# A change to a kernel

A Trainium2 kernel in raw Bass. Each change is traced through the code before it is run; then its result is given, and at the end why.

## The inputs

From the reference program:

~~~python
kernel_name = 'mk_gnn_resnorm_d2_gnn_r32_3b1dcd'
~~~

The reference program's inputs, by name, type and shape:

~~~text
x: float32 [50000, 256]
src: int32 [50000]
dst: int32 [50000]
edge_attr_128: float32 [50000, 128]
L0_gnn_W_edge: float32 [128, 256]
L0_gnn_b_edge: float32 [256]
L0_gnn_W1: float32 [256, 256]
L0_gnn_b1: float32 [256]
L0_gnn_W2: float32 [256, 256]
L0_gnn_b2: float32 [256]
L0_gnn_eps: float32 []
L0_gnn_gamma: float32 [256]
L0_gnn_beta: float32 [256]
L1_gnn_W1: float32 [256, 256]
L1_gnn_b1: float32 [256]
L1_gnn_W2: float32 [256, 256]
L1_gnn_b2: float32 [256]
L1_gnn_W3: float32 [256, 256]
L1_gnn_b3: float32 [256]
~~~

## The kernel

This version passes the check below. Parts that the changes do not touch are left out, as marked.

~~~python
from contextlib import ExitStack
import concourse.bass as bass
from concourse import mybir
P = 128
D = 256
N = 50000
E = 50000
DE = 128
PAIR = 2 * P
NP = -(-N // PAIR)
NT = 2 * NP
NPAD = NP * PAIR
QUAD = 2 * PAIR
# ... lines 14 to 17 left out
BLOCKS = 5
LAST_ROWS = 96
TABLE_STEPS = 6
GROUP_TILES = 16
DEG_STEPS = 6
FIRST = 3
SLOTS = BLOCKS * P
EPAD = NPAD + SLOTS
TAIL = N - (NP - 1) * PAIR
# ... lines 27 to 48 left out
SPLIT = ("w_edge", "w1", "g1", "g2", "g3")
class Pair:
    def __init__(self, group, place):
        self.group = group
        self.q = group * GROUP + place
        self.turn, self.slot = group * (GROUP // RING) + place // RING, place % RING
        self.quad, self.quad_slot = group * QUAD_RING + place // 2, place // 2
# ... lines 56 to 62 stand in the diff
        return self.q + 1 - back
    def has(self, back):
        return not isinstance(self.q, int) or self.q >= back
    def landed(self, dmas):
        return (self.turn + 1) * (16 * dmas)
    def group_landed(self, dmas):
        return (self.group + 1) * (16 * dmas)
# ... lines 70 to 90 left out
def columns_of(dram, q):
    return dram[bass.ds(q, 1)].rearrange("o p h n -> p (o h) n")
def rows_of(dram, q):
    return dram[bass.ds(q * PAIR, PAIR), :].rearrange("(j p) d -> p j d", p=P)
class Memory:
    def __init__(self, nc, stack):
        self.nc, self.stack = nc, stack
    def sb(self, name, shape, dt=F32):
        return self.stack.enter_context(self.nc.sbuf_tensor(name, shape, dt))
    def ps(self, name, shape=(P, 2, D)):
        return self.stack.enter_context(self.nc.psum_tensor(name, list(shape), F32))
    def sem(self, name):
        return self.stack.enter_context(self.nc.semaphore(name))
def constants(nc, keep, dram):
    c = keep
    with ExitStack() as stack:
# ... lines 107 to 110 left out
        iota_i = m.sb("iota_i", [P, QUAD], I32)
# ... lines 112 to 125 left out
        with nc.Block() as block:
# ... lines 127 to 138 left out
            def _(act):
                for k, name in enumerate(("gb1", "gb2", "gb3")):
# ... lines 141 to 151 left out
            def _(pool):
# ... lines 153 to 155 left out
                nc.gpsimd.iota(iota_i[:], pattern=[[1, QUAD]], base=0, channel_multiplier=0).then_inc(pool_done, 1)
                nc.gpsimd.iota(row_i[:], pattern=[[0, 1]], base=0, channel_multiplier=1).then_inc(pool_done, 1)
                nc.gpsimd.iota(base_i[:], pattern=[[QUAD, TABLE_QUADS], [0, BLOCKS]], base=0, channel_multiplier=0)\
# ... lines 159 to 165 left out
            def _(dve):
                for s in range(QUAD_RING):
                    nc.vector.memset(c["rows"][:, s], 0.0)
# ... lines 169 to 178 left out
                nc.vector.tensor_copy(c["iota32"][:], iota_i[:])
# ... lines 180 to 191 left out
                nc.vector.tensor_scalar(row_hi[:], c["b_edge2"][0:2, :].bitcast(F32), row[0:2, 0:1], None, ALU.mult)\
# ... lines 193 to 196 left out
                nc.vector.tensor_scalar(third[:], row[:], 2.0, None, ALU.is_equal).then_inc(dve_done, 1)
# ... lines 198 to 202 left out
                nc.vector.tensor_scalar(layer_low[:], layer_lo[:], third[:, 0:1], None, ALU.mult).then_inc(dve_done, 1)
                dve.wait_ge(dve_done, len(SPLIT) + 10)
                nc.vector.scalar_tensor_tensor(out=c["bias_row"][0:3].rearrange("p k d -> p (k d)"),
                                               in0=layer_hi[:].bitcast(F32), scalar=others[:, 0:1], in1=layer_low[:],
                                               op0=ALU.mult, op1=ALU.add)
def search(nc, keep, dram):
    c = keep
    COLS = NT
# ... lines 211 to 214 left out
    with ExitStack() as stack:
        m = Memory(nc, stack)
        dst_i = m.sb("dst_i", [P, COLS + 2], I32)
        rows = m.sb("dst_rows", [P, COLS + 3])
# ... lines 219 to 230 left out
        before = m.sb("before", [P, LIMITS])
# ... lines 232 to 234 left out
        found = m.ps("found", [P, LIMITS, 512])
# ... lines 236 to 240 left out
        with nc.Block() as block:
# ... lines 242 to 249 left out
            def _(pool):
                nc.gpsimd.iota(limit_i[:], pattern=[[HALF, 8 * (NQ + 1)]], base=0, channel_multiplier=0)\
                    .then_inc(pool_done, 1)
                nc.gpsimd.iota(own_limit_i[:, 0:1], pattern=[[0, 1]], base=0, channel_multiplier=QUAD)
                nc.gpsimd.iota(own_limit_i[:, 1:4], pattern=[[P, 3]], base=HALF, channel_multiplier=QUAD)
                nc.gpsimd.iota(own_limit_i[:, 4:7], pattern=[[P, 3]], base=2 * P, channel_multiplier=QUAD)\
# ... lines 256 to 259 left out
            def _(dve):
                nc.vector.memset(rows[:, COLS + 2:COLS + 3], 1.0)
# ... lines 262 to 265 left out
                for k, most in enumerate((P, 2 * P, 3 * P, 4 * P, 4 * P + LAST_ROWS)):
                    nc.vector.memset(bound[:, k:k + 1], float(most))
                for k, least in enumerate((2 * P, P)):
                    nc.vector.memset(bound[:, 5 + k:6 + k], float(least))
                nc.vector.tensor_copy(rows[:, COLS + 1:COLS + 2], row_start_i[:]).then_inc(chain, 1)
                dve.wait_ge(c["rows_in"], 16 * 10)
                nc.vector.tensor_copy(rows[:, 0:COLS + 1], dst_i[:, 0:COLS + 1]).then_inc(chain, 1)
                dve.wait_ge(chain, 3)
                nc.vector.tensor_scalar(upto[:], limit[:], rows[:, COLS:COLS + 1], None, ALU.is_le).then_inc(chain, 1)
                dve.wait_ge(chain, 4)
                nc.vector.scalar_tensor_tensor(out=chosen[:], in0=limit[:], scalar=rows[:, 0:1], in1=upto[:],
                                               op0=ALU.is_gt, op1=ALU.mult).then_inc(chain, 1)
                nc.vector.tensor_tensor(falls[:], rows[:, 0:COLS], rows[:, 1:COLS + 1], ALU.is_gt).then_inc(chain, 1)
                dve.wait_ge(chain, 6)
                nc.vector.tensor_reduce(broken[:, 7:8], falls[:], AX.X, ALU.add).then_inc(chain, 1)
# ... lines 281 to 285 left out
                nc.vector.tensor_reduce(count[0:NQ], less[0:NQ], AX.X, ALU.add).then_inc(chain, 1)
                dve.wait_ge(chain, 9)
                nc.vector.tensor_tensor(partly[0:NQ], count[0:NQ], found[0:NQ, :, COLS + 2], ALU.mult)\
                    .then_inc(chain, 1)
                dve.wait_ge(chain, 10)
                nc.vector.tensor_tensor(before[0:NQ], partly[0:NQ], found[0:NQ, :, COLS + 1], ALU.add)\
# ... lines 292 to 301 left out
                nc.vector.tensor_reduce(nbroken[:], broken[:], AX.X, ALU.add).then_inc(chain, 1)
# ... lines 303 to 305 left out
                nc.vector.tensor_scalar(c["fast"][:], broken_sum, 0.0, None, ALU.is_equal).then_inc(chain, 1)
                dve.wait_ge(chain, 15)
                nc.vector.tensor_copy(c["fast_i"][:], c["fast"][:])
                nc.vector.tensor_scalar(c["eps1"][:, 0:1], c["eps"][:], 1.0, None, ALU.add)
                nc.vector.tensor_scalar(c["self_w"][:], c["eps"][:], c["fast"][:, 0:1], 1.0, ALU.mult, ALU.add)
            @block.tensor
            def _(pe):
                pe.wait_ge(chain, 5)
                for t, eighth in enumerate(EIGHTHS):
                    nc.tensor.matmul(found[0:NQ, t, 0:COLS + 3],
                                     chosen[:, eighth:eighth + 8 * NQ - 7:8],
                                     rows[:], start=True, stop=True).then_inc(looked, 1)
# ... lines 318 to 322 left out
class Quad:
    def __init__(self, group, place):
        self.group, self.place = group, place
        self.q = group * QUAD_RING + place
        self.slot, self.turn, self.b = place, group, place % 2
        self.twos = group * (QUAD_RING // 2) + place // 2
    def done(self, per=1):
        return (self.q + 1) * per
    def before(self, back):
        return self.q + 1 - back
    def has(self, back):
        return not isinstance(self.q, int) or self.q >= back
    def landed(self, dmas):
        return (self.turn + 1) * (16 * dmas)
    def tile(self, j):
        return bass.ds(self.q * 4 + j, 1)
# ... lines 339 to 353 left out
def quad_rows(dram, q):
    return dram[bass.ds(q * QUAD, QUAD), :].rearrange("(j p) d -> p j d", p=P)
def quad_block(dram, q):
    return dram[bass.ds(q, 1)].rearrange("o p j d -> p (o j) d")
def tile_columns(cols, j):
    return cols[:, j * P:(j + 1) * P]
def load_quad(sp, fast, out, source, base, quad, landed, slot_free):
    for ran, rows in ((1, source), (0, base)):
        with sp.If(fast == ran):
            if quad.has(QUAD_RING):
                sp.wait_ge(slot_free, quad.before(QUAD_RING))
            sp.dma_start(out, quad_rows(rows, quad.q)).then_inc(landed, 16)
def load_root_rows(sp, c, dram, quad, landed):
    sp.dma_start(c["root_row"][0:3, quad.slot].bitcast(F32), dram["root_rows"][:, bass.ds(quad.q * QUAD, QUAD)])\
        .then_inc(landed, 16)
def gather_quads(nc, pool, c, source, gathered, rows_free, per, tables=None, beside=None):
    bound = pool.to_reg(NPAD - 1)
    for quad in range(NQ):
        slot = quad % QUAD_RING
# ... lines 373 to 376 left out
        for b in range(BLOCKS):
            n = LAST_ROWS if b == BLOCKS - 1 else P
            pool.indirect_dma_start(out=c["rows"][0:n, slot, b], out_offset=None, in_=source[:, :],
                                    in_offset=bass.IndirectOffsetOnAxis(ap=c["node"][0:n, quad, b:b + 1], axis=0),
# ... lines 381 to 385 left out
SPAN = [(0, 256), (64, 320), (192, 512), (256, 512), (384, 512)]
def select_columns(nc, c, quad, select, blocks=range(BLOCKS)):
    for b in blocks:
        first, end = SPAN[b]
        last = nc.vector.tensor_scalar(select[:, b, 0:end - first], c["iota32"][:, first:end],
                                       c["place"][:, bass.ds(quad.q, 1), b], None, ALU.is_equal)
    return last
def sum_columns(nc, c, pe, quad, out, own, rows_hi, rows_lo, select, rows_ready):
    b, s = quad.b, quad.slot
    for h in range(2):
        for j in range(4):
            nc.tensor.matmul(tile_columns(out[:, h], j), own[:, s, j, h * P:(h + 1) * P], c["ident"][:],
                             start=j == 0, stop=False, is_transpose=True, skip_group_check=True)
    pe.wait_ge(rows_ready, quad.done())
    for k, (first, end) in enumerate(SPAN):
        for h in range(2):
            for rows in (rows_hi, rows_lo):
                last = nc.tensor.matmul(out[:, h, first:end], rows[:, b, k, h * P:(h + 1) * P],
                                        select[:, b, k, 0:end - first], start=False,
                                        stop=k == BLOCKS - 1 and rows is rows_lo, skip_group_check=True)
    return last
def dense_nodes(nc, c, quad, out, parts, weight, layer=None):
    for j in range(4):
        if layer is not None:
            nc.tensor.matmul(out[:, j], c["root_row"][:, quad.slot, j * P:(j + 1) * P], c["bias_row"][:, layer],
                             start=True, stop=False)
        terms = [(h, a, w) for h in range(2) for a, w in products(parts, weight)]
        for n, (h, a, w) in enumerate(terms):
# ... lines 414 to 440 stand in the diff
        return [(parts[0], weight[0])]
    (hi, lo), (w_hi, w_lo) = parts, weight
    return [(hi, w_hi), (lo, w_hi), (hi, w_lo)]
def dense_cols(nc, out, parts, weight):
    terms = [(h, a, w) for h in range(2) for a, w in products(parts, weight)]
    for m in range(2):
        for n, (h, a, w) in enumerate(terms):
# ... lines 448 to 450 left out
def load_own(sp, fast, out, source, base, pair, landed, slot_free):
    for ran, rows in ((1, source), (0, base)):
        with sp.If(fast == ran):
            if pair.has(GROUP):
                sp.wait_ge(slot_free, pair.before(GROUP))
            sp.dma_start(out, columns_of(rows, pair.q)).then_inc(landed, 16)
def general_sum(nc, keep, dram, number, source, gin):
# ... lines 458 to 465 left out
    with ExitStack() as stack:
# ... lines 467 to 475 left out
        earlier = m.sb(name + "earlier", [P, P])
        count = m.sb(name + "count", [P, 1])
        first = m.sb(name + "first", [P, 1])
# ... lines 479 to 485 left out
        rows = c["rows"][:, 0, 0]
        current = c["rows"][:, 0, 1]
        if gin:
# ... lines 489 to 498 left out
            hist_ps = m.ps("gen_hist_ps", [P, NT])
            hist_steps = m.sem("gen_hist_steps")
            hist_done = m.sem("gen_hist_done")
            flip_ps = m.ps("gen_flip_ps", [P, 2, PAIR])
            flip_in, flip_turned, flip_copied, flip_out = (
                m.sem("gen_flip_" + n) for n in ("in", "turned", "copied", "out"))
        dst_ps = m.ps(name + "dst_ps", [P, P])
        edge_ps = m.ps(name + "edge_ps", [P, D])
        sum_ps = m.ps(name + "sum_ps", [P, D])
        with nc.Block() as block:
            @block.sync
            def _(sp):
                fast = sp.value_load(c["fast_i"][0:1, 0:1], min_val=0, max_val=1)
                with sp.If(fast == 0):
# ... lines 513 to 516 left out
                    def load_block(e):
                        sp.dma_start(ids[:], dram["edges"][bass.ds(e * P, P), :]).then_inc(block_in, 16)
                        if gin:
                            sp.dma_start(attr[:], dram["attr_t"][:, bass.ds(e * P, P)]).then_inc(block_in, 16)
# ... lines 521 to 541 left out
            def _(pool):
                bound = pool.to_reg(NPAD - 1)
                fast = pool.value_load(c["fast_i"][0:1, 0:1], min_val=0, max_val=1)
                def carry():
                    nc.gpsimd.tensor_tensor(c["spare"][:, 2:3], c["ln_eps"][:], c["ln_eps"][:], ALU.add)\
                        .then_inc(carried, 1)
                with pool.If(fast == 0):
                    carry()
                    with pool.Fori(0, NT) as e:
# ... lines 551 to 554 left out
                        pool.indirect_dma_start(out=rows, out_offset=None, in_=source[:, :],
                                                in_offset=bass.IndirectOffsetOnAxis(ap=src[:, 0:1], axis=0),
# ... lines 557 to 560 left out
                        pool.indirect_dma_start(out=current, out_offset=None, in_=base[:, :],
                                                in_offset=bass.IndirectOffsetOnAxis(ap=index[:, 0:1], axis=0),
# ... lines 563 to 566 left out
                        pool.indirect_dma_start(out=base[:, :], in_=total[:], in_offset=None,
                                                out_offset=bass.IndirectOffsetOnAxis(ap=index[:, 0:1], axis=0),
                                                bounds_check=bound, oob_is_err=False).then_inc(scattered, 16)
            @block.vector
            def _(dve):
                fast = dve.value_load(c["fast_i"][0:1, 0:1], min_val=0, max_val=1)
                with dve.If(fast == 0):
                    with dve.Fori(0, NP) as q:
                        dve.wait_ge(copy_in, (q + (done_pairs + 1)) * 16)
                        factor = c["eps1"][:, 0:1] if gin else c["eps1"][:, 1:2]
                        nc.vector.tensor_scalar(own_out[:], own[:], factor, None, ALU.mult).then_inc(scaled, 1)
                    with dve.Fori(0, NT) as e:
# ... lines 579 to 583 left out
                        nc.vector.tensor_scalar(dst_cols[:], c["ones"][:], dst[:, 0:1], None, ALU.mult)\
                            .then_inc(ids_steps, 1)
                        if gin:
# ... lines 587 to 590 left out
                            nc.vector.tensor_scalar(node_i[:], ids[:, 1:2], QUAD - 1, None, ALU.bitwise_and)\
# ... lines 592 to 599 left out
                            nc.vector.scalar_tensor_tensor(out=hi[:], in0=quad_of[:], scalar=4.0, in1=tile_of[:],
                                                           op0=ALU.mult, op1=ALU.add).then_inc(hist_steps, 1)
                            dve.wait_ge(hist_steps, e * 11 + 8)
                            nc.vector.tensor_scalar(hot_hi[:], c["iota16"][:], hi[:, 0:1], None, ALU.is_equal)\
                                .then_inc(hist_steps, 1)
                            nc.vector.tensor_scalar(hot_lo[:], c["iota16"][:, 0:P], lo[:, 0:1], None, ALU.is_equal)\
                                .then_inc(hist_steps, 1)
                            dve.wait_ge(hist_done, e + 1)
                            nc.vector.tensor_tensor(c["hist"][:, 0:NT], c["hist"][:, 0:NT], hist_ps[:], ALU.add)\
                                .then_inc(hist_steps, 1)
                        dve.wait_ge(turned, turn)
                        nc.vector.tensor_scalar(same[:], dst_ps[:], dst[:, 0:1], None, ALU.is_equal)\
                            .then_inc(index_steps, 1)
                        dve.wait_ge(index_steps, turn * 6 - 5)
                        nc.vector.tensor_tensor(earlier[:], same[:], c["below"][:], ALU.mult).then_inc(index_steps, 1)
                        dve.wait_ge(index_steps, turn * 6 - 4)
                        nc.vector.tensor_reduce(count[:], earlier[:], AX.X, ALU.add).then_inc(index_steps, 1)
                        dve.wait_ge(index_steps, turn * 6 - 3)
                        nc.vector.tensor_scalar(first[:], count[:], 0.0, None, ALU.is_equal).then_inc(index_steps, 1)
                        dve.wait_ge(index_steps, turn * 6 - 2)
                        nc.vector.scalar_tensor_tensor(out=index_f[:], in0=dst[:], scalar=float(-NO_ROW),
                                                       in1=first[:], op0=ALU.add, op1=ALU.mult)\
                            .then_inc(index_steps, 1)
                        dve.wait_ge(index_steps, turn * 6 - 1)
                        nc.vector.tensor_scalar(index[:], index_f[:], float(NO_ROW), None, ALU.add)\
                            .then_inc(index_steps, 1)
                        dve.wait_ge(gathered, turn * 32)
                        if gin:
                            dve.wait_ge(edge_done, e + 1)
                            nc.vector.tensor_tensor(msg0[:], edge_ps[:], rows, ALU.add).then_inc(msg_steps, 1)
                            dve.wait_ge(msg_steps, e * 2 + 1)
                            nc.vector.tensor_tensor(msg1[:], msg0[:], c["b_edge"][:], ALU.add).then_inc(msg_steps, 1)
                            dve.wait_ge(msg_steps, e * 2 + 2)
                            nc.vector.tensor_scalar(msg[:], msg1[:], 0.0, None, ALU.max).then_inc(msg_ready, 1)
                        else:
                            nc.vector.tensor_copy(msg[:], rows).then_inc(msg_ready, 1)
                        dve.wait_ge(summed, turn)
                        nc.vector.tensor_tensor(total[:], sum_ps[:], current, ALU.add).then_inc(added, 1)
# ... lines 638 to 667 left out
def gin_pass(nc, keep, dram):
    c = keep
    with ExitStack() as stack:
        m = Memory(nc, stack)
        attr = m.sb("attr", [P, GROUP, FIRST * P])
        own = m.sb("own", [P, GROUP, 2, D])
        attr_hi = m.sb("attr_hi", [P, 2, FIRST * P], F32R)
        attr_lo = m.sb("attr_lo", [P, 2, FIRST * P], F32R)
# ... lines 676 to 689 stand in the diff
        low = m.sb("low", [P, GROUP_QUADS, BLOCKS])
        valid = m.sb("valid", [P, GROUP_QUADS, BLOCKS])
        node = m.sb("node", [P, GROUP_QUADS, BLOCKS])
        after = m.sb("place_after", [P, GROUP_QUADS, BLOCKS])
        windows_in = m.sem("windows_in")
        windows_next = m.sem("windows_next")
        table_steps = m.sem("table_steps")
# ... lines 697 to 699 left out
        names = ("attr_rounded attr_split edge_done select_done rows_added msg_rounded "
                 "msg_split biased agg_done h0_done h0_rounded h0_split h1_done h1_ready h2_done h2_ready stats_done")
        (attr_rounded, attr_split, edge_done, select_done, rows_added, msg_rounded,
         msg_split, biased, agg_done, h0_done, h0_rounded, h0_split, h1_done, h1_ready, h2_done, h2_ready,
         stats_done) = (m.sem("gin_" + n) for n in names.split())
        LANDED = 16 * GROUP_QUADS
        def load_windows(eng, number, landed):
            for k in range(GROUP_QUADS):
                q = number * GROUP_QUADS + k
                start = eng.value_load(c["starts"][0:1, bass.ds(q, 1)], min_val=0, max_val=E)
                eng.dma_start(c["window"][:, bass.ds(q, 1)].rearrange("p o b t -> p (o b) t"),
                              dram["edges"][bass.ds(start, SLOTS), :].rearrange("(b p) t -> p b t", p=P))\
                   .then_inc(landed, 16)
        with nc.Block() as block:
            @block.sync
            def _(sp):
# ... lines 716 to 720 left out
                def step(at):
                    if pair := at(0):
                        s = pair.slot
                        start = sp.value_load(c["starts"][0:1, bass.ds(pair.quad, 1)], min_val=0, max_val=E)
                        load_own(sp, fast, own[:, pair.place], dram["x_t"], dram["base_t"], pair, loaded[pair.place], h0_done)
                        sp.dma_start(attr[:, pair.place, 0:pair.new * P],
                                     dram["attr_t"][:, bass.ds(start + pair.blocks[0] * P, pair.new * P)])\
                            .then_inc(loaded[pair.place], 16)
                    if pair := at(13):
                        sp.wait_ge(h2_ready, pair.done())
                        sp.dma_start(dram["h2"][bass.ds(pair.quad, 1), :, pair.odd].rearrange("o p c n -> p (o c) n"),
# ... lines 732 to 737 left out
            def _(pool):
                def split_attr(q):
                    columns = (FIRST if q % 2 == 0 else BLOCKS - FIRST) * P
# ... lines 741 to 747 left out
                for q in range(2 * NQ - 4, NP):
                    split_attr(q)
            @block.tensor
            def _(pe):
                for b in range(2):
                    for k in range(0, 4, 2):
                        last = nc.tensor.matmul(edge_ps[:, b, k:k + 2].rearrange("p k d -> p (k d)"), c["ones"][:],
# ... lines 755 to 767 stand in the diff
                        pe.wait_ge(biased, pair.done())
                        terms = products([attr_hi[:, b], attr_lo[:, b]], [c["w_edge_hi"], c["w_edge_lo"]])
                        for k in range(pair.new):
                            for n, (a, w) in enumerate(terms):
                                last = nc.tensor.matmul(edge_ps[:, b, k], a[:, k * P:(k + 1) * P], w[:],
                                                        start=False, stop=n == len(terms) - 1,
                                                        skip_group_check=True)
# ... lines 775 to 778 left out
                        if pair.has(1):
                            pe.wait_ge(h1_ready, pair.before(1))
                        dense_cols(nc, h1t_ps, [h0t_hi[:, b], h0t_lo[:, b]], [c["w1_hi"], c["w1_lo"]])\
                            .then_inc(h1_done, 1)
                    if pair := at(11):
                        b = pair.slot % 2
                        pe.wait_ge(h1_ready, pair.done())
                        if pair.has(1):
# ... lines 787 to 792 stand in the diff
                load_windows(act, 1, windows_next)
                act.wait_ge(c["rows_in"], 16 * 11)
                def step(at):
                    if pair := at(10):
                        b = pair.slot % 2
                        act.wait_ge(h1_done, pair.done())
                        if pair.has(2):
# ... lines 800 to 814 left out
                    if pair := at(8):
                        b = pair.slot % 2
                        act.wait_ge(h0_done, pair.done())
# ... lines 818 to 820 left out
                    if pair := at(2):
                        b = pair.slot % 2
                        act.wait_ge(loaded[pair.place], pair.group_landed(2))
                        if pair.has(2):
                            act.wait_ge(edge_done, pair.before(2))
                        nc.scalar.copy(attr_hi[:, b, 0:pair.new * P], attr[:, pair.place, 0:pair.new * P]).then_inc(attr_rounded, 1)
                    if pair := at(2):
                        b = pair.slot % 2
                        if pair.has(2):
                            act.wait_ge(rows_added, pair.before(2))
                        nc.scalar.copy(edge_ps[:, b, 0:pair.new], c["b_edge"][:].rearrange("p (o d) -> p o d", o=1)
                                       .broadcast_to([P, pair.new, D])).then_inc(biased, 1)
                    if pair := at(5):
# ... lines 834 to 841 stand in the diff
            def _(dve):
                def table(number):
                    quads = bass.ds(number * GROUP_QUADS, GROUP_QUADS)
                    if isinstance(number, int) and number == 1:
                        dve.wait_ge(windows_next, LANDED)
                    elif isinstance(number, int) and number == 0:
                        dve.wait_ge(windows_in, LANDED)
# ... lines 849 to 853 left out
                    nc.vector.tensor_scalar(low[:], raw_place[:], 0.0, c["fast"][:, 0:1], ALU.is_ge, ALU.mult)\
                        .then_inc(table_steps, 1)
                    dve.wait_ge(table_steps, number * TABLE_STEPS + 2)
                    nc.vector.scalar_tensor_tensor(out=valid[:], in0=raw_place[:], scalar=float(QUAD), in1=low[:],
                                                   op0=ALU.is_lt, op1=ALU.mult).then_inc(table_steps, 1)
                    dve.wait_ge(table_steps, number * TABLE_STEPS + 3)
                    nc.vector.scalar_tensor_tensor(out=node[:], in0=c["window"][:, quads, :, 0],
                                                   scalar=float(-NO_ROW), in1=valid[:],
                                                   op0=ALU.add, op1=ALU.mult)
                    nc.vector.scalar_tensor_tensor(out=after[:], in0=raw_place[:], scalar=1.0, in1=valid[:],
                                                   op0=ALU.add, op1=ALU.mult).then_inc(table_steps, 1)
                    dve.wait_ge(table_steps, number * TABLE_STEPS + 4)
                    nc.vector.tensor_scalar(c["node"][:, quads, :], node[:], float(NO_ROW), None, ALU.add)\
                        .then_inc(table_steps, 1)
                    nc.vector.tensor_scalar(c["place"][:, quads, :], after[:], -1.0, None, ALU.add)\
# ... lines 869 to 872 left out
                    if not isinstance(number, int) or number + 1 < TABLE_GROUPS:
                        table(number + 1)
                def step(at):
                    if pair := at(7):
                        b, s = pair.slot % 2, pair.slot
                        dve.wait_ge(agg_done, pair.done())
                        dve.wait_ge(loaded[pair.place], pair.group_landed(2))
# ... lines 880 to 886 stand in the diff
                        dve.wait_ge(gathered[pair.quad_slot], pair.rows_landed())
                        if pair.has(2):
                            dve.wait_ge(msg_rounded, pair.before(2))
                            dve.wait_ge(msg_split, pair.before(2))
                        nc.vector.tensor_tensor(raw[:, b, 0:pair.new], edge_ps[:, b, 0:pair.new],
                                                c["rows"][:, pair.quad_slot, slice(*pair.blocks)], ALU.add)\
                            .then_inc(rows_added, 1)
                    if pair := at(5):
                        b, s = pair.slot % 2, pair.slot
                        if pair.has(2):
                            dve.wait_ge(agg_done, pair.before(2))
                        select_matrices(nc, c, pair, select[:, b]).then_inc(select_done, 1)
# ... lines 899 to 905 left out
                    if pair := at(13):
                        dve.wait_ge(h2_ready, pair.done())
                        nodes = TAIL if pair.last() else PAIR
                        for h in range(2):
                            last = nc.vector.bn_stats(c["bn_stats"][:, h, bass.ds(pair.q, 1), :],
                                                      h2t[:, pair.slot, h, 0:nodes])
                        last.then_inc(stats_done, 1)
                    if pair := at(5):
                        b = pair.slot % 2
                        half, blocks = pair.quad_slot % 2, slice(*pair.blocks)
                        dve.wait_ge(msg_rounded, pair.done())
                        nc.vector.scalar_tensor_tensor(out=msg_lo[:, half, blocks], in0=raw[:, b, 0:pair.new],
                                                       scalar=0.0, in1=msg_hi[:, half, blocks].bitcast(F32), op0=ALU.max, op1=ALU.subtract)\
                            .then_inc(msg_split, 1)
                pipeline(dve, step, begin)
def norm_pass(nc, keep, dram):
# ... lines 922 to 924 left out
    with ExitStack() as stack:
        m = Memory(nc, stack)
        h2t = m.sb("h2t_in", [P, QUAD_RING, 2, 2, PAIR])
        own = m.sb("x_sb", [P, QUAD_RING, 4, D])
        zt = m.sb("zt", [P, 2, 2, QUAD])
# ... lines 930 to 954 left out
        deg_ps = m.ps("deg_ps", [P, 512])
        row_ps = m.ps("root_row_ps", [P, 4, P])
        z_ps = m.ps("z_ps", (P, 2, 4, D))
# ... lines 958 to 964 left out
        with nc.Block() as block:
            @block.sync
            def _(sp):
                def step(at):
                    if quad := at(0):
# ... lines 970 to 973 left out
                        sp.dma_start(h2t[:, s].rearrange("p o c n -> p (o c n)"),
                                     dram["h2"][bass.ds(quad.q, 1)].rearrange("q p o c n -> p (q o c n)"))\
# ... lines 976 to 982 left out
                for r, part in enumerate((row_hi, row_lo, row_hi)):
# ... lines 984 to 989 left out
            def _(pool):
                pool.wait_ge(split_done, 5)
                for quad in range(NQ):
                    if quad >= 2:
                        pool.wait_ge(counted, quad - 1)
                    for b in range(BLOCKS):
                        last = nc.gpsimd.tensor_scalar(hot_node[:, quad % 2, b], c["iota16"][:, 0:P],
                                                       node_in_tile[:, quad, b:b + 1], None, ALU.is_equal)
                    last.then_inc(hot_done, 1)
            @block.scalar
            def _(act):
# ... lines 1001 to 1003 left out
                def step(at):
                    if (quad := at(5)) and quad.place == 0:
                        act.wait_ge(deg_steps, quad.group * DEG_STEPS + 1)
                        nc.scalar.activation(root[:], c["deg"][:, bass.ds(quad.group * GROUP_TILES, GROUP_TILES)],
# ... lines 1008 to 1036 left out
            def _(pe):
                pe.wait_ge(split_done, 6)
                def step(at):
                    if quad := at(0):
                        first = quad.place * 4
                        pe.wait_ge(hot_done, quad.done())
                        if quad.place == 0 and quad.has(QUAD_RING):
                            pe.wait_ge(deg_steps, quad.group * DEG_STEPS - (DEG_STEPS - 1))
                        for b in range(BLOCKS):
                            last = nc.tensor.matmul(deg_ps[:, first:first + 4], hot_node[:, quad.b, b],
                                                    hot_tile[:, bass.ds(quad.q, 1), b].rearrange("p o t -> p (o t)"),
# ... lines 1048 to 1066 left out
            def _(dve):
                for h in range(2):
                    nc.vector.bn_aggr(bn_mv[:, h], c["bn_stats"][:, h].rearrange("p a b -> p (a b)")).then_inc(bn_steps, 1)
                nc.vector.tensor_copy(place_i[:], c["place"][:, 0:NQ]).then_inc(split_done, 1)
# ... lines 1071 to 1075 left out
                nc.vector.tensor_tensor(c["bn_a"][:], c["gamma"][:], bn_rs[:], ALU.mult).then_inc(bn_steps, 1)
                nc.vector.tensor_scalar(tile_i[:], place_i[:], 7, None, ALU.arith_shift_right).then_inc(split_done, 1)
                dve.wait_ge(bn_steps, 5)
                nc.vector.tensor_tensor(bn_ma[:], bn_mv[:, :, 0], c["bn_a"][:], ALU.mult).then_inc(bn_steps, 1)
# ... lines 1080 to 1086 left out
                nc.vector.tensor_tensor(hot_tile[:].rearrange("p q b t -> p (q b) t"),
                                        tile_of[:].rearrange("p q (b o) -> p (q b) o", o=1).broadcast_to([P, slots, 4]),
                                        c["iota32"][:, 0:4].rearrange("p (o t) -> p o t", o=1)
                                        .broadcast_to([P, slots, 4]), ALU.is_equal).then_inc(split_done, 1)
                def degree(quad):
                    here = quad.group * DEG_STEPS
                    tiles = bass.ds(quad.group * GROUP_TILES, GROUP_TILES)
                    dve.wait_ge(rooted, quad.group + 1)
                    nc.vector.reciprocal(shrunk[:], root[:]).then_inc(deg_steps, 1)
                    nc.vector.reciprocal(c["dinv2"][:, tiles], c["deg"][:, tiles])
                    dve.wait_ge(deg_steps, here + 2)
                    nc.vector.tensor_tensor(ratio[:], shrunk[:], c["deg"][:, tiles], ALU.mult).then_inc(deg_steps, 1)
                    dve.wait_ge(deg_steps, here + 3)
                    nc.vector.tensor_tensor(twice[:], ratio[:], root[:], ALU.add).then_inc(deg_steps, 1)
                    dve.wait_ge(deg_steps, here + 4)
                    nc.vector.tensor_scalar(c["root"][:, tiles], twice[:], 0.5, None, ALU.mult).then_inc(deg_steps, 1)
                    dve.wait_ge(deg_steps, here + 5)
                    nc.vector.reciprocal(c["dinv"][:, tiles], c["root"][:, tiles]).then_inc(deg_steps, 1)
                def step(at):
                    if (quad := at(5)) and quad.place == 0:
# ... lines 1107 to 1111 left out
                    if quad := at(3):
# ... lines 1113 to 1117 left out
                        nc.vector.tensor_tensor(res[:, s], z_ps[:, b], own[:, s], ALU.add).then_inc(res_added, 1)
                    if quad := at(5):
# ... lines 1120 to 1124 left out
                        nc.vector.tensor_tensor(factor[:, b], rs[:, b], c["dinv"][:, bass.ds(quad.q * 4, 4)], ALU.mult)\
# ... lines 1126 to 1132 left out
                    if quad := at(5):
                        b = quad.b
                        dve.wait_ge(scale_ready, quad.done(3) - 1)
                        nc.vector.scalar_tensor_tensor(out=shift[:, b], in0=mv[:, b, :, 0], scalar=-1.0,
                                                       in1=factor[:, b], op0=ALU.mult, op1=ALU.mult)\
# ... lines 1138 to 1147 left out
                    if (quad := at(4)) and quad.place == 0:
                        tiles = bass.ds(quad.group * GROUP_TILES, GROUP_TILES)
                        whole = not isinstance(quad.group, int) or (quad.group + 1) * GROUP_QUADS <= NQ
                        dve.wait_ge(counted, (quad.group + 1) * GROUP_QUADS if whole else NQ)
                        nc.vector.tensor_tensor(c["deg"][:, tiles], deg_ps[:, 0:GROUP_TILES], c["hist"][:, tiles],
                                                ALU.add).then_inc(deg_steps, 1)
# ... lines 1154 to 1157 left out
def gcn_pass(nc, keep, dram, name, source, target, turn, bias, weight):
    c = keep
    with ExitStack() as stack:
# ... lines 1161 to 1164 left out
        select = m.sb(name + "select", [P, 2, BLOCKS, 320], F32R)
        agg_hi = m.sb(name + "agg_hi", [P, 2, 2, QUAD], F32R)
        agg_lo = m.sb(name + "agg_lo", [P, 2, 2, QUAD], F32R)
        h = m.sb(name + "h", [P, QUAD_RING, 4, D])
        agg_ps = m.ps(name + "agg_ps", (P, 2, 2, QUAD))
        h_ps = m.ps(name + "h_ps", (P, 2, 4, D))
# ... lines 1171 to 1173 left out
        rows_rounded, rows_ready, agg_done, agg_rounded, agg_split, biased, dense_done, h_ready = (
            m.sem(name + n) for n in ("rows_rounded rows_ready agg_done agg_rounded agg_split "
                                      "biased dense_done h_ready").split())
        with nc.Block() as block:
# ... lines 1178 to 1193 left out
            def _(pe):
# ... lines 1195 to 1199 left out
                def step(at):
# ... lines 1201 to 1206 left out
                    if quad := at(2):
# ... lines 1208 to 1211 left out
                        sum_columns(nc, c, pe, quad, agg_ps[:, b], own, rows_hi, rows_lo, select, rows_ready)\
                            .then_inc(agg_done, 1)
                quad_pipeline(pe, step)
            @block.vector
            def _(dve):
                def step(at):
# ... lines 1218 to 1222 left out
                    if quad := at(1):
                        b, s = quad.b, quad.slot
                        if quad.has(2):
                            dve.wait_ge(agg_done, quad.before(2))
# ... lines 1227 to 1229 left out
                            last = nc.vector.tensor_tensor(rows_lo[:, b, k], c["rows"][:, s, k],
                                                           rows_hi[:, b, k].bitcast(F32), ALU.subtract)
# ... lines 1232 to 1234 left out
            def _(act):
                act.wait_ge(c["rows_in"], 16 * turn)
                def step(at):
# ... lines 1238 to 1244 left out
                    if quad := at(3):
                        b = quad.b
                        act.wait_ge(agg_done, quad.done())
                        if quad.has(2):
                            act.wait_ge(dense_done, quad.before(2))
                        nc.scalar.copy(agg_hi[:, b], agg_ps[:, b]).then_inc(agg_rounded, 1)
                    if quad := at(1):
                        b, s = quad.b, quad.slot
                        act.wait_ge(gathered[s], quad.landed(BLOCKS))
                        if quad.has(2):
                            act.wait_ge(agg_done, quad.before(2))
                        nc.scalar.copy(rows_hi[:, b], c["rows"][:, s]).then_inc(rows_rounded, 1)
# ... lines 1257 to 1266 left out
def last_pass(nc, keep, dram, source, layer, weight):
    c = keep
    with ExitStack() as stack:
# ... lines 1270 to 1274 left out
        select = m.sb("fin_select", [P, 2, BLOCKS, 320], F32R)
# ... lines 1276 to 1287 left out
        agg_ps = m.ps("fin_agg_ps", (P, 2, 2, QUAD))
# ... lines 1289 to 1298 left out
        with nc.Block() as block:
# ... lines 1300 to 1321 left out
            def _(pe):
                def step(at):
# ... lines 1324 to 1331 left out
                    if quad := at(2):
# ... lines 1333 to 1336 left out
                        sum_columns(nc, c, pe, quad, agg_ps[:, b], own, rows_hi, rows_lo, select, rows_ready)\
                            .then_inc(agg_done, 1)
                quad_pipeline(pe, step)
            @block.vector
            def _(dve):
                def step(at):
# ... lines 1343 to 1348 left out
                    if quad := at(1):
                        if quad.has(2):
                            dve.wait_ge(agg_done, quad.before(2))
                        select_columns(nc, c, quad, select[:, quad.b])
                    if quad := at(7):
                        b = quad.b
                        dve.wait_ge(shift_ready, quad.done(2) - 1)
                        nc.vector.tensor_tensor(shift[:, b], less_mean[:, b], rs[:, b], ALU.mult).then_inc(shift_ready, 1)
# ... lines 1357 to 1393 left out
                            last = nc.vector.tensor_tensor(rows_lo[:, b, k], c["rows"][:, s, k],
                                                           rows_hi[:, b, k].bitcast(F32), ALU.subtract)
# ... lines 1396 to 1398 left out
            def _(act):
                def step(at):
# ... lines 1401 to 1404 left out
                    if quad := at(3):
                        b = quad.b
                        act.wait_ge(agg_done, quad.done())
                        if quad.has(2):
                            act.wait_ge(dense_done, quad.before(2))
                        nc.scalar.copy(agg_hi[:, b], agg_ps[:, b]).then_inc(agg_rounded, 1)
# ... lines 1411 to 1420 left out
                    if quad := at(1):
                        b, s = quad.b, quad.slot
                        act.wait_ge(gathered[s], quad.landed(BLOCKS))
                        if quad.has(2):
                            act.wait_ge(agg_done, quad.before(2))
                        nc.scalar.copy(rows_hi[:, b], c["rows"][:, s]).then_inc(rows_rounded, 1)
# ... lines 1427 to 1458 left out
            "rows": m.sb("rows", [P, QUAD_RING, BLOCKS, D]),
# ... lines 1460 to 1467 left out
            "place": m.sb("place", [P, TABLE_QUADS, BLOCKS]),
# ... lines 1469 to 1499 left out
    def padded(a, rows, fill=0):
# ... lines 1501 to 1521 left out
~~~

## The check

Each version is built for the chip and then run in the instruction-level simulator with its race detector on. The run must end, and the outputs must be finite and agree with the reference within bounds. A version can fail by a data race, a semaphore race, a deadlock, NaN or inf, wrong values, a read of memory that it has not written, or a refusal by the build. The simulator fills memory that was never written with NaN and refuses most reads of bytes that still belong to an earlier tile.

## Change 1, to the kernel above

~~~diff
--- before.py
+++ after.py
@@ -56,7 +56,6 @@
         self.place, self.odd = place, place % 2
         self.blocks = (FIRST, BLOCKS) if self.odd else (0, FIRST)
         self.new = self.blocks[1] - self.blocks[0]
-        self.block_life = 4 if self.odd else 3
     def done(self, per=1):
         return (self.q + 1) * per
     def before(self, back):
@@ -414,27 +413,20 @@
             last = nc.tensor.matmul(out[:, j], tile_columns(a[:, h], j), w[:, h],
                                     start=False, stop=n == len(terms) - 1, skip_group_check=layer is None)
     return last
-def tile_blocks(pair, j):
-    t = 2 * pair.odd + j
-    return range(max(t - 1, 0) - pair.odd, t + 2 - pair.odd)
 def select_matrices(nc, c, pair, select):
-    for b in range(FIRST + pair.odd):
-        tiles = [j for j in range(2) if b in tile_blocks(pair, j)]
-        first, end = tiles[0] * P, (tiles[-1] + 1) * P
-        last = nc.vector.tensor_scalar(select[:, b, first:end],
-                                       c["iota32"][:, pair.odd * PAIR + first:pair.odd * PAIR + end],
-                                       c["place"][:, bass.ds(pair.quad, 1), pair.odd + b], None, ALU.is_equal)
+    for k, b in enumerate(range(*pair.blocks)):
+        first, end = SPAN[b]
+        last = nc.vector.tensor_scalar(select[:, k, 0:end - first], c["iota32"][:, first:end],
+                                       c["place"][:, bass.ds(pair.quad, 1), b], None, ALU.is_equal)
     return last
 def sum_into_columns(nc, pair, out, select, parts):
-    blocks = range(FIRST + pair.odd)
-    for h in range(2):
-        for b in blocks:
-            tiles = [j for j in range(2) if b in tile_blocks(pair, j)]
-            first, end = tiles[0] * P, (tiles[-1] + 1) * P
+    for k, b in enumerate(range(*pair.blocks)):
+        first, end = SPAN[b]
+        for h in range(2):
             for n, rows in enumerate(parts):
-                last = nc.tensor.matmul(out[:, h, first:end], rows[:, pair.odd + b, h * P:(h + 1) * P],
-                                        select[:, b, first:end], start=h == 0 and b == 0 and n == 0,
-                                        stop=h == 1 and b == blocks[-1] and n == 1, skip_group_check=True)
+                last = nc.tensor.matmul(out[:, h, first:end], rows[:, b, h * P:(h + 1) * P],
+                                        select[:, k, 0:end - first], start=b == 0 and n == 0,
+                                        stop=b == BLOCKS - 1 and n == 1, skip_group_check=True)
     return last
 def products(parts, weight):
     if len(parts) == 1:
@@ -676,14 +668,14 @@
         raw = m.sb("raw", [P, 2, FIRST, D])
         msg_hi = m.sb("msg_hi", [P, 2, BLOCKS, D], F32R)
         msg_lo = m.sb("msg_lo", [P, 2, BLOCKS, D], F32R)
-        select = m.sb("gin_select", [P, 2, FIRST + 1, PAIR], F32R)
+        select = m.sb("gin_select", [P, 2, FIRST, 320], F32R)
         h0 = m.sb("h0", [P, 2, 2, D])
         h0t_hi = m.sb("h0t_hi", [P, 2, 2, D], F32R)
         h0t_lo = m.sb("h0t_lo", [P, 2, 2, D], F32R)
         h1t = m.sb("h1t", [P, 2, 2, D])
         h2t = m.sb("h2t", [P, RING, 2, D])
         edge_ps = m.ps("edge_ps", [P, 2, 4, D])
-        agg_ps = m.ps("agg_ps", [P, 2, 2, D])
+        agg_ps = m.ps("agg_ps", [P, 2, QUAD])
         h1t_ps = m.ps("h1t_ps")
         h2t_ps = m.ps("h2t_ps")
         raw_place = m.sb("raw_place", [P, GROUP_QUADS, BLOCKS])
@@ -755,13 +747,6 @@
                                                 c["iota32"][:], start=True, stop=True)
                 last.then_inc(c["rows_in"], 16)
                 def step(at):
-                    if pair := at(6):
-                        b, half = pair.slot % 2, pair.quad_slot % 2
-                        pe.wait_ge(msg_split, pair.done())
-                        pe.wait_ge(select_done, pair.done())
-                        if pair.has(2):
-                            pe.wait_ge(h0_done, pair.before(2))
-                        sum_into_columns(nc, pair, agg_ps[:, b], select[:, b], [msg_hi[:, half], msg_lo[:, half]]).then_inc(agg_done, 1)
                     if pair := at(3):
                         b = pair.slot % 2
                         pe.wait_ge(attr_split, pair.done())
@@ -787,6 +772,13 @@
                             pe.wait_ge(h2_ready, pair.before(1))
                         dense_cols(nc, h2t_ps, [h1t[:, b]], [c["w2"]])\
                             .then_inc(h2_done, 1)
+                    if pair := at(6):
+                        b, half = pair.slot % 2, pair.quad_slot % 2
+                        pe.wait_ge(msg_split, pair.done())
+                        pe.wait_ge(select_done, pair.done())
+                        if not pair.odd and pair.has(1):
+                            pe.wait_ge(h0_done, pair.before(1))
+                        sum_into_columns(nc, pair, agg_ps, select[:, b], [msg_hi[:, half], msg_lo[:, half]]).then_inc(agg_done, 1)
                 pipeline(pe, step)
             @block.scalar
             def _(act):
@@ -834,8 +826,8 @@
                         b = pair.slot % 2
                         act.wait_ge(rows_added, pair.done())
                         half, blocks = pair.quad_slot % 2, slice(*pair.blocks)
-                        if pair.has(pair.block_life):
-                            act.wait_ge(agg_done, pair.before(pair.block_life))
+                        if pair.has(4):
+                            act.wait_ge(agg_done, pair.before(4))
                         nc.scalar.activation(msg_hi[:, half, blocks], raw[:, b, 0:pair.new], ACT.Relu).then_inc(msg_rounded, 1)
                 pipeline(act, step)
             @block.vector
@@ -880,7 +872,7 @@
                         if pair.has(2):
                             dve.wait_ge(h0_split, pair.before(2))
                         nc.vector.scalar_tensor_tensor(out=h0[:, b], in0=own[:, pair.place], scalar=c["self_w"][:, 0:1],
-                                                       in1=agg_ps[:, b], op0=ALU.mult, op1=ALU.add).then_inc(h0_done, 1)
+                                                       in1=agg_ps[:, :, pair.odd * PAIR:(pair.odd + 1) * PAIR], op0=ALU.mult, op1=ALU.add).then_inc(h0_done, 1)
                     if pair := at(4):
                         b, s = pair.slot % 2, pair.slot
                         dve.wait_ge(edge_done, pair.done())
~~~

### Trace

1. Hunks in order.
- `Pair.__init__`: `block_life` is removed.
- `select_matrices`: covers only the pair's new blocks, over `SPAN[b]`, into `select[:, k, 0:end-first]`; `tile_blocks` goes.
- `sum_into_columns`: the output becomes quad-wide, `out[:, h, first:end]`; `start` at block 0 for each `h`, `stop` at block 4.
- `gin_select`: [P,2,4,256] becomes [P,2,3,320].
- `agg_ps`: [P,2,2,D] indexed by pair parity becomes [P,2,QUAD] indexed by `h`.
- PE `at(6)` moves from first to last in `step`; its `h0_done` wait becomes `before(1)`, even pairs only.
- ACT: the `agg_done` wait before the `msg_hi` write is `before(4)` for both parities.
- DVE `at(7)`: reads `agg_ps[:, :, pair.odd*PAIR:(pair.odd+1)*PAIR]`.

2. Shapes and space. QUAD = 512 fp32 = 2 KiB, so `agg_ps[:, h]` is one bank; two banks before and after. The `SPAN` widths are 256, 256, 320, 256, 128, all within 320. An even pair has blocks 0,1,2 and an odd pair 3,4, so `k` is at most 2. `gin_select` shrinks from 8192 to 7680 bytes a partition. The largest `end` is 512, and `iota32` is copied from `iota_i` of [P, QUAD]. The DVE operand is [P,2,256], like `h0[:, b]`, and is the instruction's only PSUM input. The matmuls write fp32 into PSUM from SBUF operands. These checks close.

3. Accumulation flags. Does every column begin clean in each quad? The even pair issues, per bank, block 0 on columns 0:256 (hi with `start`, then lo), block 1 on 64:320, block 2 on 192:512. The Trainium skill, "PSUM — Partial Sum Buffer", states that a first matmul clears the written-bits of its whole bank, and that a later matmul overwrites where the bit is clear and adds where it is set. Block 1 therefore adds on 64:256 and overwrites 256:320; block 2 adds on 192:320 and overwrites 320:512. The odd pair adds block 3 on 256:512 and block 4 on 384:512. The two `start` matmuls fall in different banks, so neither clears the other's bits. All 512 columns are written before any read. How the builder treats a read before `stop` is not printed; `skip_group_check=True` stays on the call.

4. Completeness of the sum. The even pair's nodes are columns 0:256, fed by blocks 0, 1, 2; blocks 3 and 4 begin at 256 and 384. The even half is complete after the even pair's matmuls, the odd half after the odd pair's. Whether edges stay inside `SPAN` is decided in `search`: `bound` holds P..4P+96 and 2P, P, and `gcn_pass` uses the same `place` table with `SPAN`. The comparisons themselves are left out. NP = 196 is even, so the last quad has both pairs, 194 and 195.

5. Reuse of `agg_ps` by the next quad. `before(1)` is q. Pair 2 waits `h0_done >= 2`, pair 100 for 100, pair 194 for 194; `h0_done` rises once per pair at the DVE `at(7)` instruction, so these counts mean that both reads of the previous quad have completed. Pair 0 has `has(1)` false and needs none. Even pairs are covered by that line.

6. The odd pair against the even pair's read. What orders pair 1's matmuls against DVE's read for pair 0?
- DVE pair 0: `dve.wait_ge(agg_done, pair.done())`, value 1, then reads `agg_ps[:, :, 0:256]`, both banks, all 128 partitions, and increments `h0_done` to 1.
- PE pair 1: waits `msg_split >= 2` and `select_done >= 2`; `if not pair.odd` skips `h0_done`. It writes columns 256:512 of the same two banks, all 128 partitions.

The bytes are disjoint, the banks and quadrants the same. The same PSUM page warns that two engines on one bank and quadrant collide even at different addresses. In the old code pair parity selected the bank, and `before(2)` guarded its reuse.

7. Does an indirect chain give the order? The body of `pipeline` is left out; the stage numbers indicate that `at(k)` at tick t is pair t−k. DVE then runs `at(7)` of pair 0 at tick 7, and `at(5)` of pair 1 at tick 6. So `select_done` = 2 and `msg_split` = 2 both come from tick 6, ahead of the read in DVE's program. The reading holds independently: DVE's `at(5)` for pair q waits `agg_done >= before(2)`, and the read of pair q−2 comes first in that same step. PE's `at(6)` for pair 1 is at tick 7. Its earlier waits in that tick:
- `at(3)`, pair 4: `attr_split` and `biased` at 5. `biased` comes from ACT tick 6, behind `rows_added >= 3`, DVE tick 6.
- the `h1t_ps` stage lies between ACT `at(8)` and ACT `at(10)`; lines 775 to 778 are left out. At stage 9 it handles pair −2, absent at tick 7; in steady state it depends on `h0_split` of pair q−3.
- `at(11)`: `h1_ready` of pair q−5, from ACT tick t−1, where ACT `at(8)` has waited for `h0_done` of pair q−3 at most.

For a middle trip, q = 101 at tick 107, PE's knowledge reaches DVE tick 106, whose read is pair 99. The read of pair 100 is at tick 107. No chain puts it before pair 101's matmuls. In the other direction DVE waits `agg_done >= 101`, not 102. The PE write and DVE read on both banks are unordered for every quad, from pairs 0/1 to 194/195. Moving `at(6)` to the end of the step makes overlap in time less likely but adds no semaphore. This is a PSUM bank conflict.

8. The ACT wait. An even pair q writes `msg_hi[:, half, 0:3]`; `half` repeats every two quads, so the last reader is now pair q−4 alone, since odd pairs no longer read blocks 1 and 2. `before(4)` = q−3: pair 4 waits for 1, the completion of pair 0. Pair 5 waits for 2, pair 1's matmuls on blocks 3, 4. `msg_lo` is written after `msg_rounded` and inherits the order. Correct.

9. `select[:, b]` is rewritten by pair q behind `agg_done >= q−1`, the completion of pair q−2, which read that slot; PE reads only columns `0:end-first`, just written.

10. Deadlock. PE at tick t needs DVE tick t−1 and, for even pairs, DVE's `at(7)` of tick t, which needs `agg_done` from PE tick t−1 and `h0_split` of two pairs back. DVE `at(4)` at tick t needs `edge_done` from PE tick t−1. Every dependency points to earlier work; no cycle forms.

11. Weighing. Shapes, accumulation bits, message and select reuse, and progress all close. One fault remains: the odd pair's matmuls into `agg_ps` columns 256:512 have no ordering with DVE's read of columns 0:256 of the same banks. The missing order exists on every schedule and first arises at pairs 0 and 1. The bytes are disjoint, so a detector that tracks only addresses would let it through, but the check counts bank conflicts as races. The run is expected to fail as a data race.

Verdict before the run: it fails with a data race (chance of passing: 17 in 100).

### Result

The version failed with a data race.

~~~text
PsumBankConflict: PSUM bank conflict (core 0): PE WRITE(agg_ps) and the earlier DVE READ(agg_ps) both use PSUM bank 4, partitions 0-31, and nothing orders them: the earlier instruction is DVE instruction #91 and engine PE is only synchronized with DVE instructions through #90.
Prior Instruction I-6514 : DVE TensorScalarPtr wait:S[gin_loaded0]>=32 out=[dt.float32@h0_set:[[1024, 128], [1, 512]]] in=[dt.float32@own_set:[[4096, 128], [1, 512]], dt.float32@self_w_set:[[1, 128], [1, 1]], dt.float32@agg_ps_set:[[1024, 128], [512, 2], [1, 256]]] op0=AluOpType.mult reverse0=False op1=AluOpType.add reverse1=False apply_transpose=False is_tensor_scalar_addr=False is_scalar_tensor_tensor=True is_tensor_tensor_scan=False negate_second_output=False  update:S[gin_h0_done]++1
Current Instruction I-3631 :  PE Matmult wait:S[gin_select_done]>=2 out=[dt.float32@agg_ps_set+256:[[1024, 128], [1, 256]]] in=[dt.float32r@gin_select_set+960:[[1920, 128], [1, 256]], dt.float32r@msg_hi_set+768:[[2560, 128], [1, 128]]] start_tensor_calc=False stop_tensor_calc=False tile_size=(128, 128) tile_position=(0, 0) 
~~~

## Trying a fix

Steps 6 and 7 found it: DVE instruction #91 is pair 0's `h0` read; PE, known only through #90, writes `agg_ps_set+256` for pair 1 (`msg_hi_set+768` is block 3). `not pair.odd` drops the needed wait; the odd pair must await `h0_done >= q` too.

~~~diff
--- before.py
+++ after.py
@@ -777,5 +777,5 @@
                         pe.wait_ge(msg_split, pair.done())
                         pe.wait_ge(select_done, pair.done())
-                        if not pair.odd and pair.has(1):
+                        if pair.has(1):
                             pe.wait_ge(h0_done, pair.before(1))
                         sum_into_columns(nc, pair, agg_ps, select[:, b], [msg_hi[:, half], msg_lo[:, half]]).then_inc(agg_done, 1)
~~~

Pair 1 now waits for `h0_done >= 1`, pair 101 for 101, so every read of `agg_ps` precedes the next pair's matmuls, while DVE's `agg_done` wait orders the other direction. DVE's `at(7)` for pair q-1 needs PE only through the tick before that of pair q's `at(6)`, so no cycle forms. No buffer grows, and the quad-wide sum stays. The remaining risk is a fault in left-out lines or in edges outside `SPAN`, which the early stop could have hidden. Chance of passing: 92 in 100.

The patched version passed the check.

The run confirms in the simulator that the wait for both parities closes the conflict; nothing was run on a chip. It cures the fault, giving up the overlap of an odd pair's matmuls with the even pair's read. One wording needs correcting. It is PE that "is only synchronized with DVE instructions through #90".

## Why change 1 failed

The deciding rule is in the Trainium skill, "PSUM — Partial Sum Buffer": two engines on one bank and quadrant collide even at different addresses. In the original kernel `agg_ps[:, b]` gave each parity its own bank, and `h0_done >= pair.before(2)` guarded reuse. A chip would be harmed whenever the two accesses overlap in time: by that page, a collision error and mostly wrong values for the reader.

The trace in hindsight. Step 6 holds, and the message shows its pair of instructions. Step 7 rested on the left-out body of `pipeline` and a left-out PE stage; the message bears it out for pairs 0 and 1. Its remark that the move makes overlap "less likely" was not tested. Step 11's doubt about an address-only detector is settled: the check tracks banks. Steps 3 and 4 rested on unprinted `stop` handling and `SPAN` comparisons; the patched version keeps those lines and passes in the simulator. No second fault showed.

To carry over. When a change puts two pipeline items into different columns of one PSUM bank, check that each item's matmuls are ordered, by a wait or a chain of waits, against every VectorE or ScalarE access of the other item to that bank in the same 32-partition quadrants. Disjoint columns alone do not make it safe to drop such a wait.
